# A change to a kernel

A Trainium2 kernel in raw Bass. Each change is traced through the code before it is run; then its result is given, and at the end why.

## The inputs

The reference program's inputs, by name, type and shape:

~~~text
x: float32 [2, 1024, 2048]
ctx_4096: float32 [2, 2048, 2048]
g_xattn: float32 [1]
g_ffn: float32 [1]
L0_xattn_x1_scale: float32 [1]
L0_xattn_x1_zp: float32 [1]
L0_xattn_x2_scale: float32 [1]
L0_xattn_x2_zp: float32 [1]
L0_ffn_U: float32 [2048, 512]
L0_ffn_S: float32 [512]
L0_ffn_V: float32 [2048, 512]
~~~

## The kernel

This version passes the check below. Parts that the changes do not touch are left out, as marked.

~~~python
import concourse.bass as bass
from concourse import mybir
from contextlib import ExitStack
def gated_block_program(nc, x, ctx_in, params, U_t, S, V, out):
    f32, bf16, f16 = mybir.dt.float32, mybir.dt.bfloat16, mybir.dt.float16
    i32, u8 = mybir.dt.int32, mybir.dt.uint8
    ALU, ACT, AX = mybir.AluOpType, mybir.ActivationFunctionType, mybir.AxisListType
    P = 128
    NB, SEQ, D = x.shape
    RANK = V.shape[1]
    KT = D // P
    RT = RANK // P
    W = 512
    HW = 1024
    NQ = D // W
    TB = SEQ // P
    NT = NB * TB
    CK = 2
    CQ = KT // CK
    CB = NQ * CQ
    R = 4
    G = 3
    NST = 10
    NU8 = 8
    EPS = 1e-5
    MAGIC = 1.5 * 2.0 ** 23
    XS = 2.0 ** 9
    WS = 2.0 ** 14
    HS = 2.0 ** -15
    x_rows = x.rearrange("b s d -> (b s) d")
    out_rows = out.rearrange("b s d -> (b s) d")
    ctx_k = ctx_in.rearrange("b (k p) n -> b p k n", p=P)
    V_k = V.rearrange("(k p) r -> p k r", p=P)
    U_r = U_t.rearrange("(r p) o -> p r o", p=P)
    es = ExitStack()
    with es:
        def sb(name, shape, dt):
            return es.enter_context(nc.sbuf_tensor(name, shape, dt))
        def sem(name):
            return es.enter_context(nc.semaphore(name))
        q2 = sb("q2", [P, NQ, KT, W], bf16)
        v_hl = sb("v_hl", [P, KT, 2, W], f16)
        u_hl = sb("u_hl", [P, NQ, RT, 2, W], f16)
        ring = sb("ring", [P, R, D], f32)
        corr = sb("corr", [P, D], f32)
        qn = sb("qn", [P, D], bf16)
        qT = sb("qT", [P, 2, KT, P], bf16)
        xn = sb("xn", [P, HW], f32)
        xs = sb("xs", [P, 2, 2, HW], f16)
        xT = sb("xT", [P, 2, 2, KT // 2, P], f16)
        hbuf = sb("hbuf", [P, 2, 2 * RT, P], f16)
        stage = sb("stage", [P, 2, CK, W], f32)
        u8r = sb("u8r", [P, NU8, CK * W], u8)
        ident_b = sb("ident_b", [P, P], bf16)
        ones_f = sb("ones_f", [P, P], f32)
        ones_b = sb("ones_b", [P, P], bf16)
        par = sb("par", [P, 6 + RT], f32)
        const = sb("const", [P, 24], f32)
        st1 = sb("st1", [P, NQ, 6], f32)
        st2 = sb("st2", [P, R, NQ, 6], f32)
        ln1 = sb("ln1", [P, 2, 8], f32)
        ln2 = sb("ln2", [P, 2, 8], f32)
        r1p = sb("r1p", [P, R, NQ], f32)
        bvec = sb("bvec", [P, R, 2], f32)
        ssq = sb("ssq", [P, 8 + 2 * NQ], f32)
        wsc = sb("wsc", [P, 4, 1 + NQ], f32)
        us_scale = sb("us_scale", [P, NQ, RT], f32)
        cy = sb("cy", [P, NQ], f32)
        bank = [es.enter_context(nc.psum_tensor(f"bank{i}", [P, W], f32)) for i in range(8)]
        hs, hT = hbuf[:, 0, :, :], hbuf[:, 1, :, :]
        x_u8 = qn[:, HW:D].bitcast(u8)
        s_all = corr[:, 3 * W:3 * W + RANK]
        v_raw = u_hl[:, :, :, :, :].rearrange("p n r a w -> p (n r) (a w)").bitcast(f32)
        junk_v, junk_u = xs[:, 1, 1, :].bitcast(bf16), qn[:, 0:HW]
        flat2 = lambda a: a.rearrange("p a w -> p (a w)")
        v_room = v_hl[:, :, :, :].rearrange("p k a w -> p k (a w)").bitcast(f32)
        q2_room = q2[:, :, :, :].rearrange("p n k w -> p n (k w)").bitcast(f32)\
            .rearrange("p n (s a w) -> p n s a w", s=4, a=CK)
        stages = [v_room[:, CK * i:CK * i + CK, :] for i in range(8)] + [stage[:, i, :, :] for i in range(2)]
        xT_q = lambda g: xT[:, g, :, :, :].rearrange("p a k w -> p (a k) w").bitcast(bf16)
        q_in = {0: qT[:, 1, :, :], 1: xT_q(0), 2: xT_q(1)}
        qT_of = lambda t: q_in[t] if t < G else qT[:, (t + 1) % 2, :, :]
        hT_of = lambda u: hT if u < NT - 1 else qT[:, 1, 0:2 * RT, :].bitcast(f16)
        u_raws = [v_raw[:, 3 * NQ:KT, :].rearrange("p k w -> p (k w)"),
                  v_raw[:, 2 * NQ:3 * NQ, :].rearrange("p k w -> p (k w)"),
                  flat2(stage[:, :, :, :].rearrange("p s a w -> p s (a w)")),
                  flat2(u8r[:, :, :]).bitcast(f32)]
        u_raw = lambda n: u_raws[n].rearrange("p (r w) -> p r w", r=RT)
        (C_R1, C_R2, C_C1, C_C2, C_NC1, C_NC2, _, C_F2, C_TG1, C_TG2, C_AF1, C_AF2, C_A, C_AFF,
         C_SMAX, C_SMIN, C_TV, C_EPS, C_WARM) = [const[:, i:i + 1] for i in range(19)]
        C_R, C_C, C_NC, C_F, C_TG, C_AF = [const[:, i:i + 2] for i in range(0, 12, 2)]
        P_S1, P_S2, P_Z1, P_Z2 = [par[:, i:i + 1] for i in range(4)]
        P_S, P_Z, P_G, s_col = par[:, 0:2], par[:, 2:4], par[:, 4:6], par[:, 6:6 + RT]
        par_in = sem("par_in")
        x_in = [[sem(f"x_in{i}_{n}") for n in range(NQ)] for i in range(R)]
        s_in = sem("s_in")
        stage_in = [sem(f"stage_in{i}") for i in range(NST)]
        room_in = [sem(f"room_in{i}") for i in range(4)]
        v_in = [sem(f"v_in{i}") for i in range(CQ)]
        u_in = [sem(f"u_in{n}") for n in range(NQ)]
        qT_in = sem("qT_in")
        xT_in = [sem(f"xT_in{g}") for g in range(2)]
        hT_in = sem("hT_in")
# ... lines 104 to 126 left out
        row_ready = sem("row_ready")
        t_written = sem("t_written")
        t_read = sem("t_read")
        x1_row = sem("x1_row")
        x1_pre = sem("x1_pre")
        s1_done = sem("s1_done")
        x1_ready = sem("x1_ready")
        st2_ready = sem("st2_ready")
        xn_ready = sem("xn_ready")
        xs_hi = sem("xs_hi")
        xs_lo = sem("xs_lo")
        mm3_half = sem("mm3_half")
        mm3_done = sem("mm3_done")
        h_hi = sem("h_hi")
        h_lo = sem("h_lo")
        y_done = sem("y_done")
        y_ready = sem("y_ready")
        sq_done = sem("sq_done")
        norm_sum = sem("norm_sum")
        norm_total = sem("norm_total")
        norm_root = sem("norm_root")
        norm_ready = sem("norm_ready")
        split_hi = sem("split_hi")
        split_lo = sem("split_lo")
        xt = lambda t: ring[:, t % R, :]
        xq = lambda t, n: ring[:, t % R, n * W:(n + 1) * W]
        unit = lambda t, n: G * n + t if t < G else NQ * t + n
        part_count = lambda t, h=1: 2 * t + h + 1 if t < G else 2 * G + t - G + 1
        WHOLE = (1, 5, 27, 31)
        on_dve = lambda c: c in WHOLE or c >= CQ and c % 2 == 1
        act_u8 = lambda c: c + 1 - sum(i <= c for i in WHOLE)
        dve_count = lambda c: sum(on_dve(i) for i in range(c + 1))
        pool_count = lambda c: c + 1 - dve_count(c)
        unit_bank = lambda t, n: bank[4 * (n % 2) + t] if t < G else bank[(unit(t, n) - NQ * G) % 3]
        colsum_bank = lambda b, n: bank[4 * (n % 2) + 3] if b == 0 else bank[n]
        h_bank = lambda u: bank[3 + u % 2]
        y_bank = lambda i: bank[5 + i % 3]
        chunk = lambda c: (c // CB, c % CB // CQ, c % CQ)
        q2_chunk = lambda c: flat2(q2[:, c % CB // CQ, CK * (c % CQ):CK * (c % CQ) + CK, :])
        KORD = [[12, 13, 14, 15, 8, 9, 10, 11], [0, 1, 2, 3, 4, 5, 6, 7]]
        VORD = [k // 2 for g in KORD for k in g[::2]]
        VP = KT // 2
        GROUPS = ((0, 1), (1, NQ + 1))
        xhalf = lambda t, g: ring[:, t % R, (1 - g) * HW:(2 - g) * HW]
        S1_END = lambda t: unit(t, NQ - 1) + 1
# ... lines 172 to 181 left out
        LANDED = {c: 16 * sum(SPOT[i][1] is SPOT[c][1] for i in range(c + 1)) for c in range(2 * CB)}
        NEXT = {SPOT[c][2]: c for c in range(CB, 2 * CB) if SPOT[c][2] is not None}
        block = es.enter_context(nc.Block())
        @block.gpsimd
        def _(pool):
            def op2(c):
                b, n, i = chunk(c)
                pool.wait_ge(ctx_u8, act_u8(c))
                if c == 0:
                    pool.wait_ge(centre_ready, 1)
                if b > 0:
                    pool.wait_ge(s1_done, unit(TB * b - 1, n) + 1)
                nc.gpsimd.tensor_scalar(q2_chunk(c), u8r[:, c % NU8, :], C_NC2, 1.0, ALU.add, ALU.mult)\
                    .then_inc(q2_pool, 1)
            def pre_row(t):
                pool.wait_ge(q_u8, part_count(t))
                pool.wait_ge(row_ready, t + 1)
                nc.gpsimd.tensor_scalar(xt(t), xt(t), bvec[:, t % R, 1:2], 1.0, ALU.add, ALU.mult).then_inc(x1_row, 1)
            def pre(t, n):
                pool.wait_ge(x1_row, t + 1)
                pool.wait_ge(corr_ready, NQ * (t // TB) + n + 1)
                nc.gpsimd.tensor_tensor(xq(t, n), xq(t, n), corr[:, n * W:(n + 1) * W], ALU.add).then_inc(x1_pre, 1)
# ... lines 204 to 231 left out
        def _(sp):
            def load_x(t, n):
                if t >= R:
                    sp.wait_ge(y_stored[t % R][n], 16 * (t // R))
                sp.dma_start(xq(t, n), x_rows[t * P:(t + 1) * P, n * W:(n + 1) * W]).then_inc(x_in[t % R][n], 16)
            def load_chunk(c):
                b, n, i = chunk(c)
                if c >= NST and c - NST in WHOLE:
                    sp.wait_ge(ctx_u8_dve, WHOLE.index(c - NST) + 1)
                elif c >= NST:
                    sp.wait_ge(ctx_u8, act_u8(c - NST))
                sp.dma_start(SPOT[c][0], ctx_k[b, :, CK * i:CK * i + CK, n * W:(n + 1) * W]).then_inc(SPOT[c][1], 16)
            def load_v(j):
                sp.dma_start(v_raw[:, 2 * j:2 * j + 2, :], V_k[:, 2 * j:2 * j + 2, :]).then_inc(v_in[j], 16)
            def q_transpose(t):
                sp.wait_ge(qn_ready, part_count(t))
                if t > G:
                    sp.wait_ge(s1_done, S1_END(t - 2 if t > G + 1 else 0))
                sp.dma_start_transpose(qT_of(t), qn[:, :]).then_inc(qT_in, 16)
            def x_transpose(u):
                for g in range(2):
                    sp.wait_ge(xs_hi, 2 * u + g + 1)
                    sp.wait_ge(xs_lo, 2 * u + g + 1)
                    if u >= 1:
                        sp.wait_ge(mm3_half, 2 * (u - 1) + g + 1)
                    else:
                        sp.wait_ge(s1_done, S1_END(G - 1))
                    sp.dma_start_transpose(xT[:, g, :, :, :].rearrange("p a k w -> p (a k) w"),
                                           flat2(xs[:, g, :, :])).then_inc(xT_in[g], 16)
            def h_transpose(u):
                sp.wait_ge(h_hi, u + 1)
                sp.wait_ge(h_lo, u + 1)
                if u == NT - 1:
                    sp.wait_ge(s1_done, S1_END(NT - 2))
                elif u >= 1:
                    sp.wait_ge(y_done, NQ * u)
                sp.dma_start_transpose(hT_of(u), hs.rearrange("p k w -> p (k w)")).then_inc(hT_in, 16)
            def store(u, n):
                sp.wait_ge(y_ready, NQ * u + n + 1)
                sp.dma_start(out_rows[u * P:(u + 1) * P, n * W:(n + 1) * W], xq(u, n)).then_inc(y_stored[u % R][n], 16)
            def turn(u, h=True):
                store(u, 0)
# ... lines 274 to 282 left out
                if u + R < NT:
                    load_x(u + R, 2)
                    load_x(u + R, 3)
            sp.dma_start(par[:, :], params).then_inc(par_in, 16)
            for n in (2, 3):
                load_x(0, n)
# ... lines 289 to 297 left out
            for n in range(NQ):
                load_x(3, n)
            sp.dma_start(s_all, S.rearrange("(o a) -> o a", o=1).to_broadcast([P, RANK])).then_inc(s_in, 16)
            for c in range(12, 2 * CQ + 4):
                load_chunk(c)
# ... lines 303 to 343 left out
            for i in range(R):
                for n in range(NQ):
                    sp.wait_ge(y_stored[i][n], 16 * (NT // R))
        @block.tensor
        def _(pe):
            def q_pieces(t):
                for h in range(2):
                    if t == 2:
                        pe.wait_ge(t_read, h + 1)
                    pe.wait_ge(qn_ready, part_count(t, h))
                    dst = bank[4 + 2 * (t % 2) + h][:, :].bitcast(bf16)
                    for k in range(8):
                        mm = nc.tensor.transpose(dst[:, k * P:(k + 1) * P], qn[:, (8 * h + k) * P:(8 * h + k + 1) * P],
                                                 ident_b[:, :])
                    mm.then_inc(t_written, 1)
            def need_chunk(c):
                if on_dve(c):
                    pe.wait_ge(q2_dve, dve_count(c))
                else:
                    pe.wait_ge(q2_pool, pool_count(c))
            def colsum(b, n, k0=0, k1=KT):
                if k0 == 0 and b == 0 and n >= 2:
                    pe.wait_ge(corr_ready, n - 1)
                if k0 == 0 and b > 0:
                    if n < NQ - 1:
                        pe.wait_ge(x1_ready, S1_END(TB - 1))
                    else:
                        pe.wait_ge(h_hi, TB - 1)
# ... lines 372 to 377 left out
                if k1 == KT:
                    mm.then_inc(colsum_done, 1)
            def s1_part(t, n, k0=0, k1=KT):
                i = unit(t, n)
                if k0 == 0:
# ... lines 383 to 387 left out
                    else:
                        if n == 0:
                            pe.wait_ge(qT_in, 16 * (t - G + 1))
                        if i < NQ * G + 3:
                            pe.wait_ge(x1_ready, unit(i - NQ * G, 2) + 1)
# ... lines 393 to 401 left out
                if k1 == KT:
                    mm.then_inc(s1_done, 1)
            def s1(t):
                for n in range(NQ):
                    s1_part(t, n)
            def mm3(u):
# ... lines 408 to 417 left out
                for g in range(2):
                    pe.wait_ge(xT_in[g], 16 * (u + 1))
                    for a, k in enumerate(KORD[g]):
                        if u == 0 and a % 2 == 0:
                            pe.wait_ge(split_lo, VORD.index(k // 2) + 1)
                        hi, lo = xT[:, g, 0, k % 8, :], xT[:, g, 1, k % 8, :]
                        first, last = g == 0 and a == 0, g == 1 and a == 7
# ... lines 425 to 429 left out
            def mm4(u):
                pe.wait_ge(hT_in, 16 * (u + 1))
                for n in range(NQ):
# ... lines 433 to 440 left out
                    if u == 0:
                        pe.wait_ge(split_lo, VP + RT * (n + 1))
                    t_hi, t_lo = hT_of(u)[:, 0:RT, :], hT_of(u)[:, RT:2 * RT, :]
                    for r in range(RT):
# ... lines 445 to 449 left out
            def norm_sums(g):
                c0, c1 = 8 * g, 8 * g + 8
                pe.wait_ge(sq_done, c1)
                if g == 0:
                    pe.wait_ge(corr_ready, NQ - 1)
                    dst = bank[3][:, c0:c1]
                else:
                    pe.wait_ge(corr_ready, NQ)
                    dst = bank[7][:, c0:c1]
                nc.tensor.matmul(dst, ones_f[:, :], ssq[:, c0:c1], start=True, stop=True).then_inc(norm_sum, 1)
# ... lines 460 to 523 left out
        def _(act):
            def op1(c):
                act.wait_ge(SPOT[c][1], LANDED[c])
                if c >= NU8 and c < CB or c >= CB + NU8:
                    if on_dve(c - NU8):
                        act.wait_ge(q2_dve, dve_count(c - NU8))
                    else:
                        act.wait_ge(q2_pool, pool_count(c - NU8))
                nc.scalar.activation(u8r[:, c % NU8, :], flat2(SPOT[c][0]), ACT.Identity,
                                     bias=P_Z2, scale=C_R2).then_inc(ctx_u8, 1)
            def refill(c):
                b, n, i = chunk(c)
                if SPOT[c][2] is not None:
                    act.wait_ge(ctx_u8, act_u8(SPOT[c][2]))
                act.dma_start(SPOT[c][0], ctx_k[b, :, CK * i:CK * i + CK, n * W:(n + 1) * W]).then_inc(SPOT[c][1], 16)
            def stream(a, b):
                for i in range(a, b):
                    op1(CB + i)
                    if CB + i in NEXT:
                        refill(NEXT[CB + i])
            def op2(t):
                if t < G:
                    for h in range(2):
                        act.wait_ge(q_u8, part_count(t, h))
                        if h == 1:
                            act.wait_ge(qn_ready, part_count(t, 0))
                        nc.scalar.activation(qn[:, h * HW:(h + 1) * HW], x_u8[:, h * HW:(h + 1) * HW], ACT.Identity,
                                             bias=C_NC1, accum_out=r1p[:, t % R, h:h + 1]).then_inc(qn_ready, 1)
                else:
                    act.wait_ge(q_u8, part_count(t))
                    if t >= R:
                        act.wait_ge(row_ready, t - R + 1)
                    nc.scalar.activation(qn[:, :], x_u8, ACT.Identity, bias=C_NC1,
                                         accum_out=r1p[:, t % R, 0:1]).then_inc(qn_ready, 1)
            def qT_half(t, h):
                act.wait_ge(t_written, 2 * t + h + 1)
                nc.scalar.activation(qT_of(t)[:, 8 * h:8 * h + 8, :].rearrange("p k w -> p (k w)"),
                                     bank[4 + 2 * (t % 2) + h][:, :].bitcast(bf16), ACT.Copy).then_inc(t_read, 1)
            def root1(t):
                act.wait_ge(var1_ready, t + 1)
                nc.scalar.activation(ln1[:, t % 2, 3:4], ln1[:, t % 2, 1:2], ACT.Sqrt, bias=C_EPS).then_inc(root1_ready, 1)
            def root2(u):
                act.wait_ge(var2_ready, u + 1)
                nc.scalar.activation(ln2[:, u % 2, 3:4], ln2[:, u % 2, 1:2], ACT.Sqrt, bias=C_EPS).then_inc(root2_ready, 1)
            def weight_root(g):
                w0, w1 = GROUPS[g]
                act.wait_ge(norm_total, g + 1)
                nc.scalar.activation(wsc[:, 1, w0:w1], wsc[:, 0, w0:w1], ACT.Sqrt).then_inc(norm_root, 1)
            def x_hi(u):
                act.wait_ge(ln2_ready, u + 1)
                for g in range(2):
                    if u > 0:
                        act.wait_ge(xT_in[g], 16 * u)
                    nc.scalar.activation(xs[:, g, 0, :], xhalf(u, g), ACT.Identity, bias=ln2[:, u % 2, 7:8],
                                         scale=ln2[:, u % 2, 5:6]).then_inc(xs_hi, 1)
            def hid_hi(u):
                act.wait_ge(mm3_half, 2 * u + 2)
                if u > 0:
                    act.wait_ge(hT_in, 16 * u)
                else:
                    act.wait_ge(s1_done, S1_END(G - 1))
                nc.scalar.activation(hs[:, 0:RT, :].rearrange("p k w -> p (k w)"), h_bank(u)[:, :], ACT.Copy, scale=HS)\
                    .then_inc(h_hi, 1)
            def column_correction(b, n):
                act.wait_ge(colsum_done, NQ * b + n + 1)
                if b > 0:
                    act.wait_ge(x1_pre, unit(TB * b - 1, n) + 1)
                elif n == 0:
                    act.wait_ge(const_ready, 1)
                elif n == NQ - 1:
                    act.wait_ge(smax_ready, 1)
                nc.scalar.activation(corr[:, n * W:(n + 1) * W], colsum_bank(b, n)[:, :], ACT.Identity,
                                     bias=C_AFF, scale=C_AF1).then_inc(corr_ready, 1)
            squares = [0]
            def square(i, src, junk):
                if squares[0]:
                    act.wait_ge(sq_done, squares[0])
                squares[0] += 1
                nc.scalar.activation(junk, src, ACT.Square, accum_out=ssq[:, i:i + 1]).then_inc(sq_done, 1)
            def v_square(j):
                act.wait_ge(v_in[j], 16)
                square(j, v_raw[:, 2 * j:2 * j + 2, :].rearrange("p k w -> p (k w)"), junk_v)
            def u_squares(n):
                act.wait_ge(u_in[n], 16)
                act.wait_ge(qT_in, 16)
                for i in range(2):
                    square(8 + 2 * n + i, u_raws[n][:, i * HW:(i + 1) * HW], junk_u)
            def v_high(i):
                act.wait_ge(norm_ready, 1)
                k = slice(2 * VORD[i], 2 * VORD[i] + 2)
                if i == 0:
                    act.wait_ge(ctx_u8, act_u8(CB - 1))
                    act.wait_ge(ctx_u8_dve, len(WHOLE))
                nc.scalar.activation(v_hl[:, k, 0, :], v_raw[:, k, :], ACT.Copy, scale=wsc[:, 3, 0:1])\
                    .then_inc(split_hi, 1)
            def u_load(n):
                if n == 2:
                    act.wait_ge(ctx_u8, act_u8(CB - 1))
                elif n == 3:
                    act.wait_ge(q2_pool, pool_count(CB - 1))
                    act.wait_ge(q2_dve, dve_count(CB - 1))
                else:
                    act.wait_ge(split_lo, 2 * n + 2)
                act.dma_start(u_raw(n), U_r[:, :, n * W:(n + 1) * W]).then_inc(u_in[n], 16)
            def u_high(n):
                act.wait_ge(norm_ready, 2)
                act.wait_ge(split_lo, VP + RT * (0, 0, 2, 2)[n])
                for r in range(RT):
                    nc.scalar.activation(u_hl[:, n, r, 0, :], u_raw(n)[:, r, :], ACT.Copy, scale=us_scale[:, n, r:r + 1])\
                        .then_inc(split_hi, 1)
            for n in (0, 1):
                act.dma_start(xq(0, n), x_rows[0:P, n * W:(n + 1) * W]).then_inc(x_in[0][n], 16)
            act.wait_ge(par_in, 16)
            nc.scalar.activation(C_TG, P_G, ACT.Tanh).then_inc(tanh_ready, 1)
            act.wait_ge(setup_ready, 4)
            nc.scalar.activation(C_WARM, C_EPS, ACT.Sqrt)
            root1(0)
            op1(0)
# ... lines 642 to 668 left out
            op1(24)
            op1(25)
            v_square(VORD[0])
            op1(26)
            op1(28)
            column_correction(0, 2)
            v_square(VORD[1])
            op1(29)
            op1(30)
            for j in VORD[2:5]:
                v_square(j)
            column_correction(0, 3)
            for j in VORD[5:8]:
                v_square(j)
            u_load(2)
            weight_root(0)
            u_load(3)
            root2(0)
            v_high(0)
            v_high(1)
            x_hi(0)
            for i in range(2, VP):
                v_high(i)
            u_load(0)
            u_squares(2)
            root2(1)
            u_squares(3)
            u_load(1)
            x_hi(1)
            u_squares(0)
            u_squares(1)
            root2(2)
            hid_hi(0)
            weight_root(1)
            u_high(0)
            x_hi(2)
            u_high(1)
            hid_hi(1)
            u_high(2)
            u_high(3)
            root2(3)
            x_hi(3)
            hid_hi(2)
            root1(4)
            op2(4)
            act.wait_ge(split_lo, VP + RT * NQ)
            refill(CB)
            refill(CB + 1)
# ... lines 717 to 734 left out
            hid_hi(5)
            act.wait_ge(s1_done, S1_END(TB - 1))
            for i in range(8, 12):
                refill(CB + i)
# ... lines 739 to 769 left out
        def _(dve):
            ts, stt, tt = nc.vector.tensor_scalar, nc.vector.scalar_tensor_tensor, nc.vector.tensor_tensor
            smalls = [0]
            def step(ins):
                smalls[0] += 1
                ins.then_inc(small, 1)
                dve.wait_ge(small, smalls[0])
            def early(ins):
                smalls[0] += 1
                ins.then_inc(small, 1)
            def ratios():
                dve.wait_ge(par_in, 16)
                nc.vector.reciprocal(C_R, P_S).then_inc(ratio_ready, 1)
                dve.wait_ge(ratio_ready, 1)
                step(ts(C_C, P_Z, 0.0, 255.0, ALU.max, ALU.min))
                step(ts(C_C, C_C, MAGIC, None, ALU.add))
                step(ts(C_C, C_C, MAGIC, None, ALU.subtract))
                ts(C_NC, C_C, -1.0, None, ALU.mult).then_inc(centre_ready, 1)
                dve.wait_ge(centre_ready, 1)
            def constants():
                step(tt(C_F, P_Z, C_C, ALU.subtract))
                dve.wait_ge(tanh_ready, 1)
                step(ts(C_A, C_TG1, P_S1, P_S2, ALU.mult, ALU.mult))
                step(ts(C_AF, C_F, C_A, -1.0, ALU.mult, ALU.mult))
                ts(C_AFF, C_AF1, -float(D), C_F2, ALU.mult, ALU.mult).then_inc(const_ready, 1)
                dve.wait_ge(const_ready, 1)
            def largest_s():
                dve.wait_ge(s_in, 16)
                step(nc.vector.tensor_reduce(C_SMAX, s_all, AX.X, ALU.max))
                step(nc.vector.tensor_reduce(C_SMIN, s_all, AX.X, ALU.min))
                ts(C_SMAX, C_SMIN, -1.0, C_SMAX, ALU.mult, ALU.max).then_inc(smax_ready, 1)
                dve.wait_ge(smax_ready, 1)
            def sums1(t):
                for n in range(NQ):
                    dve.wait_ge(x_in[t % R][n], 16 * (t // R + 1))
                    ins = nc.vector.bn_stats(st1[:, n, :], xq(t, n))
                ins.then_inc(st_done, 1)
            def variance1(t):
                mean, neg = ln1[:, t % 2, 0:1], ln1[:, t % 2, 2:3]
                dve.wait_ge(st_done, t + 1)
                nc.vector.bn_aggr(ln1[:, t % 2, 0:2], st1[:, :, :]).then_inc(var1_ready, 1)
                dve.wait_ge(var1_ready, t + 1)
                early(ts(neg, mean, -1.0, None, ALU.mult))
            def quantise(t):
                neg, root, y, scale, bias = [ln1[:, t % 2, i:i + 1] for i in range(2, 7)]
                dve.wait_ge(root1_ready, t + 1)
                step(nc.vector.reciprocal(y, root))
                step(ts(scale, y, C_R1, None, ALU.mult))
                step(ts(bias, neg, scale, P_Z1, ALU.mult, ALU.add))
                if 0 < t <= G:
                    dve.wait_ge(t_written, 2 * t)
                elif t > G:
                    dve.wait_ge(qT_in, 16 * (t - G))
                if t == R:
                    dve.wait_ge(sq_done, 16)
                if t < G:
                    for h in range(2):
                        ts(x_u8[:, h * HW:(h + 1) * HW], ring[:, t % R, h * HW:(h + 1) * HW], scale, bias,
                           ALU.mult, ALU.add).then_inc(q_u8, 1)
                else:
                    ts(x_u8, xt(t), scale, bias, ALU.mult, ALU.add).then_inc(q_u8, 1)
            def row_correction(t):
                dve.wait_ge(qn_ready, part_count(t))
                if t >= R:
                    dve.wait_ge(x1_row, t - R + 1)
                if t < G:
                    ins = ts(bvec[:, t % R, 1:2], r1p[:, t % R, 0:1], r1p[:, t % R, 1:2], C_AF2, ALU.add, ALU.mult)
                else:
                    ins = ts(bvec[:, t % R, 1:2], r1p[:, t % R, 0:1], C_AF2, None, ALU.mult)
                ins.then_inc(row_ready, 1)
            def op2(c):
                b, n, i = chunk(c)
                if c in WHOLE:
                    dve.wait_ge(SPOT[c][1], LANDED[c])
                    if c >= NU8:
                        dve.wait_ge(q2_dve, dve_count(c - NU8))
                    ts(u8r[:, c % NU8, :], flat2(SPOT[c][0]), C_R2, P_Z2, ALU.mult, ALU.add).then_inc(ctx_u8_dve, 1)
                    dve.wait_ge(ctx_u8_dve, WHOLE.index(c) + 1)
                else:
                    dve.wait_ge(ctx_u8, act_u8(c))
                if b > 0:
                    dve.wait_ge(s1_done, unit(TB * b - 1, n) + 1)
                ts(q2_chunk(c), u8r[:, c % NU8, :], C_NC2, None, ALU.add).then_inc(q2_dve, 1)
            def op2_b1(*odd):
                for i in odd:
                    op2(CB + i)
            def x1_unit(t, n):
                i = unit(t, n)
                dve.wait_ge(x1_pre, i + 1)
                dve.wait_ge(s1_done, i + 1)
                stt(xq(t, n), unit_bank(t, n)[:, :], C_A, xq(t, n), ALU.mult, ALU.add).then_inc(x1_ready, 1)
                dve.wait_ge(x1_ready, i + 1)
                nc.vector.bn_stats(st2[:, t % R, n, :], xq(t, n)).then_inc(st2_ready, 1)
            def x1_units(t, ns):
                for n in ns:
                    x1_unit(t, n)
            def variance2(u):
                mean, neg = ln2[:, u % 2, 0:1], ln2[:, u % 2, 2:3]
                dve.wait_ge(st2_ready, S1_END(u))
                if u >= 2:
                    dve.wait_ge(xs_hi, 2 * (u - 1))
                nc.vector.bn_aggr(ln2[:, u % 2, 0:2], st2[:, u % R, :, :]).then_inc(var2_ready, 1)
                dve.wait_ge(var2_ready, u + 1)
                early(ts(neg, mean, -1.0, None, ALU.mult))
            def scale2(u):
                neg, root, y, scale, _, bias = [ln2[:, u % 2, i:i + 1] for i in range(2, 8)]
                dve.wait_ge(root2_ready, u + 1)
                step(nc.vector.reciprocal(y, root))
                step(ts(scale, y, XS, None, ALU.mult))
                ts(bias, neg, scale, None, ALU.mult).then_inc(ln2_ready, 1)
            def stats2(u):
                variance2(u)
                scale2(u)
            def x_lo(u):
                mean, scale = ln2[:, u % 2, 0:1], ln2[:, u % 2, 5:6]
                for g in range(2):
                    if 2 * u + g > 0:
                        dve.wait_ge(xs_lo, 2 * u + g)
                    ts(xn[:, :], xhalf(u, g), mean, scale, ALU.subtract, ALU.mult).then_inc(xn_ready, 1)
                    dve.wait_ge(xn_ready, 2 * u + g + 1)
                    dve.wait_ge(xs_hi, 2 * u + g + 1)
                    tt(xs[:, g, 1, :], xn[:, :], xs[:, g, 0, :], ALU.subtract).then_inc(xs_lo, 1)
            def hid_lo(u):
                dve.wait_ge(h_hi, u + 1)
                flat = lambda a: a.rearrange("p k w -> p (k w)")
                stt(flat(hs[:, RT:2 * RT, :]), h_bank(u)[:, :], HS, flat(hs[:, 0:RT, :]), ALU.mult, ALU.subtract)\
                    .then_inc(h_lo, 1)
            def y_unit(u, n):
                i = NQ * u + n
                dve.wait_ge(y_done, i + 1)
                stt(xq(u, n), y_bank(i)[:, :], cy[:, n:n + 1], xq(u, n), ALU.mult, ALU.add).then_inc(y_ready, 1)
            def y_units(u):
                for n in range(NQ):
                    y_unit(u, n)
            def norm_sum_up(g):
                w0, w1 = GROUPS[g]
                dve.wait_ge(norm_sum, g + 1)
                if g == 0:
                    sums = bank[3][:, 0:8]
                else:
                    sums = bank[7][:, 8:16].rearrange("p (n a) -> p n a", a=2)
                nc.vector.tensor_reduce(wsc[:, 0, w0:w1], sums, AX.X, ALU.add).then_inc(norm_total, 1)
            def norm(g):
                w0, w1 = GROUPS[g]
                root, power, scale = [wsc[:, i, w0:w1] for i in range(1, 4)]
                dve.wait_ge(norm_root, g + 1)
                step(ts(root, root, C_SMAX if g else 1.0, 1e-30, ALU.mult, ALU.max))
                step(ts(power.bitcast(i32), root.bitcast(i32), 0x7F800000, None, ALU.bitwise_and))
                step(nc.vector.reciprocal(scale, power))
                step(ts(scale, scale, WS, None, ALU.mult))
                if g == 0:
                    step(ts(C_TV, power, 1.0 / (XS * HS * WS * WS), None, ALU.mult))
                    ts(C_TV, C_TV, C_TG2, None, ALU.mult).then_inc(norm_ready, 1)
                else:
                    step(ts(cy[:, :], power, C_TV, None, ALU.mult))
                    for n in range(NQ):
                        ins = ts(us_scale[:, n, :], s_col, wsc[:, 3, 1 + n:2 + n], None, ALU.mult)
                    ins.then_inc(norm_ready, 1)
                dve.wait_ge(norm_ready, g + 1)
            def v_low(i):
                k = slice(2 * VORD[i], 2 * VORD[i] + 2)
                dve.wait_ge(split_hi, i + 1)
                stt(v_hl[:, k, 1, :], v_raw[:, k, :], wsc[:, 3, 0:1], v_hl[:, k, 0, :], ALU.mult, ALU.subtract)\
                    .then_inc(split_lo, 1)
            def u_low(n):
                for r in range(RT):
                    dve.wait_ge(split_hi, VP + RT * n + r + 1)
                    stt(u_hl[:, n, r, 1, :], u_raw(n)[:, r, :], us_scale[:, n, r:r + 1], u_hl[:, n, r, 0, :],
                        ALU.mult, ALU.subtract).then_inc(split_lo, 1)
            ratios()
            sums1(0)
            variance1(0)
            quantise(0)
            op2(1)
            sums1(1)
            variance1(1)
            quantise(1)
# ... lines 947 to 954 left out
            for n in range(NQ - 1):
# ... lines 956 to 961 left out
                for t in range(G):
                    x1_unit(t, n)
                if n == 1:
                    largest_s()
                    row_correction(3)
            norm_sum_up(0)
            x1_unit(0, NQ - 1)
            norm(0)
            stats2(0)
            v_low(0)
            v_low(1)
            x1_unit(1, NQ - 1)
            x1_unit(2, NQ - 1)
            x_lo(0)
            x1_unit(3, 0)
            v_low(2)
            v_low(3)
            stats2(1)
            v_low(4)
            v_low(5)
            x1_unit(3, 1)
            v_low(6)
            v_low(7)
            x1_unit(3, 2)
            x_lo(1)
            x1_unit(3, 3)
            variance2(2)
            hid_lo(0)
            scale2(2)
            norm_sum_up(1)
            norm(1)
            u_low(0)
            x_lo(2)
            u_low(1)
            hid_lo(1)
            u_low(2)
            y_unit(0, 0)
            u_low(3)
            y_unit(0, 1)
            stats2(3)
            y_unit(0, 2)
            y_unit(0, 3)
            x_lo(3)
            sums1(4)
            hid_lo(2)
            variance1(4)
            y_unit(1, 0)
# ... lines 1009 to 1012 left out
            y_unit(1, 3)
            x1_unit(4, 0)
            sums1(5)
            variance1(5)
            x1_unit(4, 1)
            quantise(5)
            x1_units(4, (2, 3))
            stats2(4)
            row_correction(5)
            x_lo(4)
            hid_lo(3)
            y_units(2)
            x1_unit(5, 0)
            sums1(6)
            variance1(6)
            x1_unit(5, 1)
            quantise(6)
            x1_units(5, (2, 3))
# ... lines 1031 to 1112 left out
_SCALARS = ['L0_xattn_x1_scale', 'L0_xattn_x2_scale', 'L0_xattn_x1_zp', 'L0_xattn_x2_zp', 'g_xattn', 'g_ffn']
_OUTS = [((2, 1024, 2048), 'float32')]
def kernel(**inputs):
# ... lines 1116 to 1121 left out
    S = _np.asarray(inputs['L0_ffn_S'])
# ... lines 1123 to 1125 left out
    for name, a in (('x', inputs['x']), ('ctx_4096', inputs['ctx_4096']), ('params', params),
# ... lines 1127 to 1129 left out
        args.append(nc.dram_tensor(f"in_{name}_dram", a.shape, _mybir.dt.from_np(a.dtype), kind="ExternalInput").ap())
    for i, (shape, dtype) in enumerate(_OUTS):
        dt = _mybir.dt.from_np(_np.dtype(dtype))
        args.append(nc.dram_tensor(f"out_{i}_dram", shape, dt, kind="ExternalOutput").ap())
# ... lines 1134 to 1137 left out
~~~

## The check

Each version is built for the chip and then run in the instruction-level simulator with its race detector on. The run must end, and the outputs must be finite and agree with the reference within bounds. A version can fail by a data race, a semaphore race, a deadlock, NaN or inf, wrong values, a read of memory that it has not written, or a refusal by the build. The simulator fills memory that was never written with NaN and refuses most reads of bytes that still belong to an earlier tile. The race detector takes semaphore waits and drains, with what follows from them, as order. Queue order serves between TensorE's matmuls and transposes, except in the row-tile case below; on another engine it does not order a compute instruction's write after an earlier compute instruction's read, whatever the distance. It also counts as data races, when nothing orders them, two engines on one PSUM bank and 32-partition quadrant, reads included; two matmuls from different row tiles of one tiling mode into one bank and quadrant; and two Pool instructions in which different Q7 cores both read or both write the same 16 partitions, the cores being counted from each operand's start partition. A wait on an engine's compute instruction covers its earlier compute instructions. Most reads of SBUF or PSUM bytes last written under another tensor's name are refused, padding included.

## Change 1, to the kernel above

~~~diff
--- before.py
+++ after.py
@@ -22,6 +22,7 @@
     G = 3
     NST = 10
     NU8 = 8
+    XN_ACT = 3
     EPS = 1e-5
     MAGIC = 1.5 * 2.0 ** 23
     XS = 2.0 ** 9
@@ -71,7 +72,7 @@
         x_u8 = qn[:, HW:D].bitcast(u8)
         s_all = corr[:, 3 * W:3 * W + RANK]
         v_raw = u_hl[:, :, :, :, :].rearrange("p n r a w -> p (n r) (a w)").bitcast(f32)
-        junk_v, junk_u = xs[:, 1, 1, :].bitcast(bf16), qn[:, 0:HW]
+        junk = hT.rearrange("p k w -> p (k w)").bitcast(bf16)
         flat2 = lambda a: a.rearrange("p a w -> p (a w)")
         v_room = v_hl[:, :, :, :].rearrange("p k a w -> p k (a w)").bitcast(f32)
         q2_room = q2[:, :, :, :].rearrange("p n k w -> p n (k w)").bitcast(f32)\
@@ -81,11 +82,12 @@
         q_in = {0: qT[:, 1, :, :], 1: xT_q(0), 2: xT_q(1)}
         qT_of = lambda t: q_in[t] if t < G else qT[:, (t + 1) % 2, :, :]
         hT_of = lambda u: hT if u < NT - 1 else qT[:, 1, 0:2 * RT, :].bitcast(f16)
-        u_raws = [v_raw[:, 3 * NQ:KT, :].rearrange("p k w -> p (k w)"),
-                  v_raw[:, 2 * NQ:3 * NQ, :].rearrange("p k w -> p (k w)"),
-                  flat2(stage[:, :, :, :].rearrange("p s a w -> p s (a w)")),
-                  flat2(u8r[:, :, :]).bitcast(f32)]
-        u_raw = lambda n: u_raws[n].rearrange("p (r w) -> p r w", r=RT)
+        u_homes = [(qn[:, :].bitcast(f32), flat2(qT[:, 1, :, :]).bitcast(f32)),
+                   (flat2(v_raw[:, 3 * NQ:3 * NQ + 2, :]), flat2(v_raw[:, 3 * NQ + 2:KT, :])),
+                   (flat2(stage[:, 0, :, :]), flat2(stage[:, 1, :, :])),
+                   (flat2(u8r[:, 0:4, :]).bitcast(f32), flat2(u8r[:, 4:8, :]).bitcast(f32))]
+        u_half = lambda n, i: u_homes[n][i]
+        u_raw = lambda n, r: u_homes[n][r // 2][:, r % 2 * W:(r % 2 + 1) * W]
         (C_R1, C_R2, C_C1, C_C2, C_NC1, C_NC2, _, C_F2, C_TG1, C_TG2, C_AF1, C_AF2, C_A, C_AFF,
          C_SMAX, C_SMIN, C_TV, C_EPS, C_WARM) = [const[:, i:i + 1] for i in range(19)]
         C_R, C_C, C_NC, C_F, C_TG, C_AF = [const[:, i:i + 2] for i in range(0, 12, 2)]
@@ -133,6 +135,7 @@
         x1_ready = sem("x1_ready")
         st2_ready = sem("st2_ready")
         xn_ready = sem("xn_ready")
+        xn_act = sem("xn_act")
         xs_hi = sem("xs_hi")
         xs_lo = sem("xs_lo")
         mm3_half = sem("mm3_half")
@@ -261,6 +264,8 @@
             def h_transpose(u):
                 sp.wait_ge(h_hi, u + 1)
                 sp.wait_ge(h_lo, u + 1)
+                if u == 0:
+                    sp.wait_ge(sq_done, 16)
                 if u == NT - 1:
                     sp.wait_ge(s1_done, S1_END(NT - 2))
                 elif u >= 1:
@@ -570,12 +575,18 @@
                 act.wait_ge(norm_total, g + 1)
                 nc.scalar.activation(wsc[:, 1, w0:w1], wsc[:, 0, w0:w1], ACT.Sqrt).then_inc(norm_root, 1)
             def x_hi(u):
+                scale, bias = ln2[:, u % 2, 5:6], ln2[:, u % 2, 7:8]
                 act.wait_ge(ln2_ready, u + 1)
                 for g in range(2):
                     if u > 0:
                         act.wait_ge(xT_in[g], 16 * u)
-                    nc.scalar.activation(xs[:, g, 0, :], xhalf(u, g), ACT.Identity, bias=ln2[:, u % 2, 7:8],
-                                         scale=ln2[:, u % 2, 5:6]).then_inc(xs_hi, 1)
+                    nc.scalar.activation(xs[:, g, 0, :], xhalf(u, g), ACT.Identity, bias=bias, scale=scale)\
+                        .then_inc(xs_hi, 1)
+                    if u < XN_ACT:
+                        if 2 * u + g > 0:
+                            act.wait_ge(xs_lo, 2 * u + g)
+                        nc.scalar.activation(xn[:, :], xhalf(u, g), ACT.Identity, bias=bias, scale=scale)\
+                            .then_inc(xn_act, 1)
             def hid_hi(u):
                 act.wait_ge(mm3_half, 2 * u + 2)
                 if u > 0:
@@ -595,19 +606,18 @@
                 nc.scalar.activation(corr[:, n * W:(n + 1) * W], colsum_bank(b, n)[:, :], ACT.Identity,
                                      bias=C_AFF, scale=C_AF1).then_inc(corr_ready, 1)
             squares = [0]
-            def square(i, src, junk):
+            def square(i, src):
                 if squares[0]:
                     act.wait_ge(sq_done, squares[0])
                 squares[0] += 1
                 nc.scalar.activation(junk, src, ACT.Square, accum_out=ssq[:, i:i + 1]).then_inc(sq_done, 1)
             def v_square(j):
                 act.wait_ge(v_in[j], 16)
-                square(j, v_raw[:, 2 * j:2 * j + 2, :].rearrange("p k w -> p (k w)"), junk_v)
+                square(j, v_raw[:, 2 * j:2 * j + 2, :].rearrange("p k w -> p (k w)"))
             def u_squares(n):
-                act.wait_ge(u_in[n], 16)
-                act.wait_ge(qT_in, 16)
+                act.wait_ge(u_in[n], 32)
                 for i in range(2):
-                    square(8 + 2 * n + i, u_raws[n][:, i * HW:(i + 1) * HW], junk_u)
+                    square(8 + 2 * n + i, u_half(n, i))
             def v_high(i):
                 act.wait_ge(norm_ready, 1)
                 k = slice(2 * VORD[i], 2 * VORD[i] + 2)
@@ -617,19 +627,24 @@
                 nc.scalar.activation(v_hl[:, k, 0, :], v_raw[:, k, :], ACT.Copy, scale=wsc[:, 3, 0:1])\
                     .then_inc(split_hi, 1)
             def u_load(n):
-                if n == 2:
+                if n == 0:
+                    act.wait_ge(qT_in, 16)
+                    act.wait_ge(s1_done, S1_END(0))
+                elif n == 1:
+                    act.wait_ge(split_lo, 2)
+                elif n == 2:
                     act.wait_ge(ctx_u8, act_u8(CB - 1))
-                elif n == 3:
+                else:
                     act.wait_ge(q2_pool, pool_count(CB - 1))
                     act.wait_ge(q2_dve, dve_count(CB - 1))
-                else:
-                    act.wait_ge(split_lo, 2 * n + 2)
-                act.dma_start(u_raw(n), U_r[:, :, n * W:(n + 1) * W]).then_inc(u_in[n], 16)
+                for i in range(2):
+                    act.dma_start(u_half(n, i).rearrange("p (r w) -> p r w", r=2),
+                                  U_r[:, 2 * i:2 * i + 2, n * W:(n + 1) * W]).then_inc(u_in[n], 16)
             def u_high(n):
                 act.wait_ge(norm_ready, 2)
-                act.wait_ge(split_lo, VP + RT * (0, 0, 2, 2)[n])
+                act.wait_ge(split_lo, VP + RT * (0, 0, 0, 2)[n])
                 for r in range(RT):
-                    nc.scalar.activation(u_hl[:, n, r, 0, :], u_raw(n)[:, r, :], ACT.Copy, scale=us_scale[:, n, r:r + 1])\
+                    nc.scalar.activation(u_hl[:, n, r, 0, :], u_raw(n, r), ACT.Copy, scale=us_scale[:, n, r:r + 1])\
                         .then_inc(split_hi, 1)
             for n in (0, 1):
                 act.dma_start(xq(0, n), x_rows[0:P, n * W:(n + 1) * W]).then_inc(x_in[0][n], 16)
@@ -675,36 +690,33 @@
             v_square(VORD[1])
             op1(29)
             op1(30)
+            u_load(2)
             for j in VORD[2:5]:
                 v_square(j)
             column_correction(0, 3)
+            u_load(0)
+            u_load(3)
             for j in VORD[5:8]:
                 v_square(j)
-            u_load(2)
+            u_squares(2)
             weight_root(0)
-            u_load(3)
+            u_squares(0)
             root2(0)
-            v_high(0)
-            v_high(1)
             x_hi(0)
-            for i in range(2, VP):
+            for i in range(VP):
                 v_high(i)
-            u_load(0)
-            u_squares(2)
             root2(1)
+            u_load(1)
             u_squares(3)
-            u_load(1)
             x_hi(1)
-            u_squares(0)
             u_squares(1)
             root2(2)
             hid_hi(0)
             weight_root(1)
-            u_high(0)
+            for n in range(3):
+                u_high(n)
             x_hi(2)
-            u_high(1)
             hid_hi(1)
-            u_high(2)
             u_high(3)
             root2(3)
             x_hi(3)
@@ -821,7 +833,7 @@
                 elif t > G:
                     dve.wait_ge(qT_in, 16 * (t - G))
                 if t == R:
-                    dve.wait_ge(sq_done, 16)
+                    dve.wait_ge(split_lo, VP + RT)
                 if t < G:
                     for h in range(2):
                         ts(x_u8[:, h * HW:(h + 1) * HW], ring[:, t % R, h * HW:(h + 1) * HW], scale, bias,
@@ -868,6 +880,8 @@
                 dve.wait_ge(st2_ready, S1_END(u))
                 if u >= 2:
                     dve.wait_ge(xs_hi, 2 * (u - 1))
+                if 2 <= u < XN_ACT + 2:
+                    dve.wait_ge(xn_act, 2 * (u - 1))
                 nc.vector.bn_aggr(ln2[:, u % 2, 0:2], st2[:, u % R, :, :]).then_inc(var2_ready, 1)
                 dve.wait_ge(var2_ready, u + 1)
                 early(ts(neg, mean, -1.0, None, ALU.mult))
@@ -880,15 +894,19 @@
             def stats2(u):
                 variance2(u)
                 scale2(u)
+            def x_lo_half(u, g):
+                mean, scale = ln2[:, u % 2, 0:1], ln2[:, u % 2, 5:6]
+                if u < XN_ACT:
+                    dve.wait_ge(xn_act, 2 * u + g + 1)
+                else:
+                    dve.wait_ge(xs_lo, 2 * u + g)
+                    ts(xn[:, :], xhalf(u, g), mean, scale, ALU.subtract, ALU.mult).then_inc(xn_ready, 1)
+                    dve.wait_ge(xn_ready, 2 * (u - XN_ACT) + g + 1)
+                dve.wait_ge(xs_hi, 2 * u + g + 1)
+                tt(xs[:, g, 1, :], xn[:, :], xs[:, g, 0, :], ALU.subtract).then_inc(xs_lo, 1)
             def x_lo(u):
-                mean, scale = ln2[:, u % 2, 0:1], ln2[:, u % 2, 5:6]
-                for g in range(2):
-                    if 2 * u + g > 0:
-                        dve.wait_ge(xs_lo, 2 * u + g)
-                    ts(xn[:, :], xhalf(u, g), mean, scale, ALU.subtract, ALU.mult).then_inc(xn_ready, 1)
-                    dve.wait_ge(xn_ready, 2 * u + g + 1)
-                    dve.wait_ge(xs_hi, 2 * u + g + 1)
-                    tt(xs[:, g, 1, :], xn[:, :], xs[:, g, 0, :], ALU.subtract).then_inc(xs_lo, 1)
+                x_lo_half(u, 0)
+                x_lo_half(u, 1)
             def hid_lo(u):
                 dve.wait_ge(h_hi, u + 1)
                 flat = lambda a: a.rearrange("p k w -> p (k w)")
@@ -934,7 +952,7 @@
             def u_low(n):
                 for r in range(RT):
                     dve.wait_ge(split_hi, VP + RT * n + r + 1)
-                    stt(u_hl[:, n, r, 1, :], u_raw(n)[:, r, :], us_scale[:, n, r:r + 1], u_hl[:, n, r, 0, :],
+                    stt(u_hl[:, n, r, 1, :], u_raw(n, r), us_scale[:, n, r:r + 1], u_hl[:, n, r, 0, :],
                         ALU.mult, ALU.subtract).then_inc(split_lo, 1)
             ratios()
             sums1(0)
@@ -968,34 +986,33 @@
             x1_unit(0, NQ - 1)
             norm(0)
             stats2(0)
-            v_low(0)
-            v_low(1)
             x1_unit(1, NQ - 1)
             x1_unit(2, NQ - 1)
-            x_lo(0)
+            x_lo_half(0, 0)
             x1_unit(3, 0)
-            v_low(2)
-            v_low(3)
-            stats2(1)
-            v_low(4)
-            v_low(5)
-            x1_unit(3, 1)
+            x_lo_half(0, 1)
+            v_low(0)
+            variance2(1)
+            v_low(1)
+            scale2(1)
+            for i in range(2, 6):
+                v_low(i)
+            x_lo_half(1, 0)
             v_low(6)
             v_low(7)
-            x1_unit(3, 2)
-            x_lo(1)
-            x1_unit(3, 3)
+            x_lo_half(1, 1)
             variance2(2)
             hid_lo(0)
             scale2(2)
             norm_sum_up(1)
             norm(1)
-            u_low(0)
+            x1_unit(3, 1)
+            for n in range(3):
+                u_low(n)
             x_lo(2)
-            u_low(1)
             hid_lo(1)
-            u_low(2)
             y_unit(0, 0)
+            x1_units(3, (2, 3))
             u_low(3)
             y_unit(0, 1)
             stats2(3)
~~~

### Trace

1. Hunks in order.
- `XN_ACT = 3` is new.
- `junk` becomes hT (hbuf[:,1]) viewed as bf16; it was xs and qn.
- U's raw homes change: n=0 to qn and qT[:,1]; n=1 to v_raw rows 12..15; n=2 stays in stage and n=3 in u8r. Each is now two halves.
- New semaphore `xn_act`.
- `h_transpose(0)` also waits `sq_done` 16.
- `x_hi` for u<3 also writes xn on ACT.
- `square`, `u_squares`, `u_load` and `u_high` are reworked: `u_in` reaches 32, and the `qT_in` wait leaves `u_squares`.
- The ACT order changes.
- quantise(4) waits `split_lo` 12 instead of `sq_done` 16.
- `variance2` gains an `xn_act` wait, and `x_lo` is split into halves.
- `u_low` uses the new home accessor.
- The DVE order changes: x1_unit(3,1..3) move later.

2. Shapes. With KT=16, RT=4, CQ=8, CB=32, HW=1024: qn is 2048 bf16, so 1024 fp32. qT[:,1] is 16·128 bf16, so 1024 fp32. Two v_raw rows are 1024, stage[:,i] is 2·512, and four u8r slots are 4096 bytes, so 1024 fp32. `u_raw(n, r)` takes half r//2, columns r%2·512, matching the DMA of U_r rows 2i..2i+1. hT is 8·128 f16, so 1024 bf16, equal to a square's source length. All agree, and DMAs touch only SBUF and DRAM.

3. Are the two DMAs on one `u_in[n]` a semaphore hazard? The only printed consumer waits `u_in[n], 32`, the full total, so partial completions cannot satisfy it.

4. Home 0, writer side. qn was last read by q_transpose(3), whose completion is `qT_in` 16. qT[:,1] is `q_in[0]`, read by s1(0); its last unit is unit(0,3)=9, and `act.wait_ge(s1_done, S1_END(0))` waits 10. qT_of(3) is qT[:,0], untouched.

5. Home 0, reuse side. quantise(4) writes x_u8 in qn after `split_lo` 12, which is u_low(0) complete. u_low(0) waited `split_hi` of u_high(0), and that ACT instruction covers the earlier u_squares(0). op2(4) waits q_u8, and q_transpose(4), which writes qT[:,1], waits qn_ready. The chain holds without the old sq_done wait.

6. Home 1. VORD is [6,7,4,5,0,1,2,3]; v_low(0) and v_low(1) read rows 12..15. `act.wait_ge(split_lo, 2)` covers them and, through split_hi, v_high and the squares. These rows are u_hl[:,3], which u_high(3) overwrites after split_lo 8+4·2=16, meaning u_low(1) is done. u_high(0..2) write u_hl[:,0..2], which now only V occupied; split_lo 8 closes them.

7. Home 2 is loaded earlier. The chunks in stage slots 8 and 9 look like 28 and 29, by load_chunk's `c - NST` wait (the SPOT lines are left out). The wait is ctx_u8 ≥ act_u8(31)=28, and op1(30) is the 28th, so both conversions are done. Home 3 keeps its q2_pool and q2_dve waits.

8. junk in hT. Every square waits for the previous one. h_transpose(0) now waits sq_done 16 (8 V squares and 8 U squares), and u_squares(1) precedes hid_hi(0) on ACT. The order is sound and no cycle forms. The first eight squares are still the V ones, as norm_sums(0) needs: VORD[5:8] precede u_squares(2).

9. Can u_load(0) deadlock? ACT waits s1_done 10 with five V squares done, while PE's norm_sums(0) waits sq_done 8. If PE issued norm_sums(0) before s1 unit (0,3), both would stop. The PE sequence is left out. DVE's norm_sum_up(0) comes before x1_unit(0,3), but unit (0,3) needs only bank 4 free (x1_ready of (0,1)) and chunks 24..31; DVE need not pass norm_sum_up for it. In the earlier order three squares also follow column_correction(0,3), so a norm_sums(0) ahead of colsum(0,3) would have stalled PE. The cycle is not shown by any printed line; it stays a risk.

10. The early qT_in wait has a similar form: q_transpose(3) waits only on qn_ready 7 itself, and row_correction(3) at n==1 already required that value. Its place in SP's list is left out.

11. xn handshake. For u=0, g=0, ACT writes xn and xn_act becomes 1; DVE waits 1 and xs_hi 1, then increments xs_lo to 1. For g=1 ACT waits xs_lo 1, and so on to u=2: xs_lo 5, xn_act 6. For u=3 DVE waits xs_lo 6, writes xn, and xn_ready 1 = 2·0+0+1. At u=7, g=1, xn_ready is 10, also matching. There is no overwrite before read.

12. ACT/DVE interleaving. ACT x_hi(0) g=1 waits xs_lo 1, from x_lo_half(0,0), which follows x1_unit(2,3). DVE then does x1_unit(3,0). Formerly x1_unit(3,0) and (3,1) preceded v_low(6), which mm3(0) needs, so PE issues those units before mm3(0). scale2(1) needs root2(1) after all v_high, which need norm(0). x_lo_half(1,0) needs xn_act 3; ACT gets there after split_lo 2, u_squares(3), xT_in[0] 16 and xs_lo 2. Half 1 needs xT_in[1] 16, whose transpose needs xs_lo 2. No circle.

13. ln2 reuse. variance2(2) waits xs_hi 2 and xn_act 2; u=3 waits 4; u=4 waits 6. For u=5, x_lo(3) was on DVE and waited xn_ready. The ring is protected too: y_unit overwrites xq(u,n) after DVE has waited on that row's xn_act.

14. Late x1_unit(3,1..3). Unit 15 needs bank 0 again, freed by unit 12, still early. Formerly all of s1(3) was consumed before u_low(0), so PE issues it before mm4(0), which needs u_low(3). Hence x1_units(3,(2,3)) before u_low(3) do not block. stats2(3) follows them. Hidden waits in mm4 and s1_part are left out; bank reuse by y_bank needs at most units 10 and 11.

15. Numerics. ACT computes scale·x+bias with bias = -mean·scale in fp32; against (x-mean)·scale this differs by fp32 rounding, harmless here. The operands are SBUF fp32 with [P,1] scale and bias, legal on ACT.

16. Weighing. The printed data hazards close. The riskiest new access is U's first piece in qn and qT[:,1], closed by `act.wait_ge(s1_done, S1_END(0))`, the qT_in wait and `dve.wait_ge(split_lo, VP + RT)`. The residual danger is that same s1_done wait against PE's unseen order, a hang. The forecast is a pass.

Verdict before the run: it passes the check (chance of passing: 77 in 100).

### Result

The version passed the check.

## Why change 1 passed

A near version deadlocked:

~~~text
DeadlockException: Deadlock detected!
simulate(): machine quiescent with 48 timeline(s) still parked — deadlock:
  core 0 I-1352: parked on SemWait { wait: SyncWait { sync_type: semaphore, id: 192, ant_name: Some("x1_ready"), wait_mode: sem_ge_imm, wait_value: Some(13), wait_reg: None }, receive_overhead_ns: 29 }
  core 0 I-158: parked on SemWait
~~~

From that version to this one (the hunks that bear on the fault; 9 others are left out):

~~~diff
--- before.py
+++ after.py
@@ -984,7 +988,9 @@
             stats2(0)
             x1_unit(1, NQ - 1)
+            x1_unit(2, NQ - 1)
+            x_lo_half(0, 0)
+            x1_unit(3, 0)
+            x_lo_half(0, 1)
             v_low(0)
-            x_lo(0)
-            x1_unit(3, 0)
             variance2(1)
             v_low(1)
@@ -996,5 +1002,4 @@
             v_low(7)
             x_lo_half(1, 1)
-            x1_unit(2, NQ - 1)
             variance2(2)
             hid_lo(0)
~~~

The easiest thing to break was the DVE order of the x1 units. Each `x1_unit` increments `x1_ready` once, then waits on `dve.wait_ge(x1_ready, i + 1)`. The count equals i + 1 only if the units are issued in index order on DVE, a rule that comes from the code.

Here `x1_unit(2, NQ - 1)` has i = 3·3+2 = 11 and stands before `x1_unit(3, 0)`, i = 4·3+0 = 12. The later units keep that order too: 13 after `norm(1)`, then 14 and 15 after `y_unit(0, 0)`.

The near version issued unit 12 with unit 11 still ahead, behind `x_lo_half(1, 1)`. Units 0 to 10 had given 11, and unit 12 raised the count to 12. The wait for 13 then needed unit 11, which stood later on the same engine.

The message names `x1_ready` with `wait_value: Some(13)`. The engine of I-1352 is not printed, and another waiter on 13 than that DVE wait would be stuck at the same count of 12.

The home of U's first piece (n = 0) holds by `act.wait_ge(s1_done, S1_END(0))` for qT, `act.wait_ge(qT_in, 16)` for qn, and `dve.wait_ge(split_lo, VP + RT)` before qn is rewritten.

On a chip. No chip run of this version is shown, and a pass in the simulator leaves that open.

The trace in hindsight. The forecast was right. Steps 4 to 6 and 11 to 13 carry the data and handshake argument.

Step 12 noted that `x_lo_half(0,0)` follows `x1_unit(2,3)`, and step 14 followed the delayed units. Neither tested the DVE's own wait for i + 1 against issue order, the point on which the near version hung; step 16 named the U load as the riskiest place instead.

The pass settles the hang doubts of steps 9 and 10 for the simulator. Both rested on left-out PE or SP order, as did the bank reuse in step 14. Step 7's slot numbers were inferred, since the SPOT lines are left out.

To carry over. When calls that increment a shared semaphore and then wait on it for their own index plus one are reordered on an engine, list their indices in the new issue order and check that the count reaches each wait without a later call.
